# A change to a kernel

A Trainium2 kernel in raw Bass. Each change is traced through the code before it is run; then its result is given, and at the end why.

## The inputs

From the reference program:

~~~python
kernel_name = 'mk_gnn_ffn_d2_gnn_r8_2bf898'
~~~

The reference program's inputs, by name, type and shape:

~~~text
x: float32 [6250, 256]
src: int32 [106250]
dst: int32 [106250]
edge_attr_3: float32 [106250, 3]
L0_gnn_W: float32 [256, 256]
L0_gnn_a_src: float32 [8, 32]
L0_gnn_a_dst: float32 [8, 32]
L0_gnn_edge_W: float32 [256, 3]
L0_gnn_edge_b: float32 [256]
L0_gnn_bias: float32 [256]
L0_ffn_W_fx: float32 [256, 512]
L0_ffn_b_fx: float32 [512]
L0_ffn_W_x: float32 [256, 512]
L0_ffn_b_x: float32 [512]
L0_ffn_W_slice: float32 [64, 64]
L0_ffn_b_slice: float32 [64]
L0_ffn_W_q: float32 [64, 64]
L0_ffn_W_k: float32 [64, 64]
L0_ffn_W_v: float32 [64, 64]
L0_ffn_W_out: float32 [512, 256]
L0_ffn_b_out: float32 [256]
L0_ffn_temperature: float32 [1, 8, 1, 1]
L1_gnn_W_u: float32 [8, 256]
L1_gnn_b_u: float32 [8]
L1_gnn_W_v: float32 [8, 256]
L1_ffn_Wr: float32 [256, 8]
L1_ffn_br: float32 [8]
L1_ffn_ln_g: float32 [8, 256]
L1_ffn_ln_b: float32 [8, 256]
L1_ffn_W1: float32 [8, 256, 1024]
L1_ffn_b1: float32 [8, 1024]
L1_ffn_W2: float32 [8, 1024, 256]
L1_ffn_b2: float32 [8, 256]
~~~

## The kernel

This version passes the check below. Parts that the changes do not touch are left out, as marked.

~~~python
import numpy as np
import concourse.bass as bass
from concourse import mybir
from contextlib import ExitStack
F32 = mybir.dt.float32
BF16 = mybir.dt.bfloat16
I32 = mybir.dt.int32
ALU = mybir.AluOpType
ACT = mybir.ActivationFunctionType
AX = mybir.AxisListType.X
N = 6250
E = 106250
D = 256
H = 8
HD = D // H
# ... lines 16 to 18 left out
Q = 128
# ... lines 20 to 22 left out
C = 4
# ... lines 24 to 29 left out
MW = D + H
CMAX = (E // C + 3 * QT + 6 * WIN) // 4 * 4
# ... lines 32 to 36 left out
X = 8
# ... lines 38 to 45 left out
    def link(self, ins, wait=True):
        ins.then_inc(self.sem, 1)
        self.n += 1
        if wait:
            self.wait()
    def wait(self, n=None):
# ... lines 52 to 58 left out
def take(eng, sem):
    eng.wait_ge(sem, 1)
    eng.sem_inc(sem, -1)
def over(ap, axis, n):
    a = ap.unsqueeze(axis)
    shape = list(a.shape)
    shape[axis] = n
    return a.broadcast_to(shape)
# ... lines 67 to 78 left out
    def sb(self, name, shape, dt=F32):
        return self.stack.enter_context(self.nc.sbuf_tensor(name, shape, dt))
# ... lines 81 to 85 left out
class Norm:
# ... lines 87 to 90 left out
    def tile(self, v, t, x):
        return v.bn_stats(self.st[:, bass.ds(t, 1), :].rearrange("p a c -> p (a c)"), x.rearrange("p a c -> p (a c)"))
    def statistics(self, eng, v, x):
        n = self.unroll
        with eng.Fori(0, self.nt // n) as u:
            for r in range(n):
                self.tile(v, n * u + r, x[:, bass.ds(n * u + r, 1), :])
    def variance(self, v, ch, done, ts=slice(None)):
        st = self.st[:, ts, :]
        a, b, rstd, nbias = (ap[:, ts] for ap in (self.a, self.b, self.rstd, self.nbias))
        ch.link(v.tensor_tensor(a, st[:, :, 1], st[:, :, 4], ALU.subtract))
# ... lines 102 to 107 left out
    def scales(self, v, ch, done, ts=slice(None)):
# ... lines 109 to 111 left out
def sort_nodes(nc, K, ins, dr):
    with ExitStack() as stack:
        m = Mem(nc, stack)
        J, R, RB, W, GT, PG, B = 2, 10, 5, 10, 10, 5, 2
# ... lines 116 to 203 left out
        with nc.Block() as block:
            @block.sync
            def _(sp):
# ... lines 207 to 221 left out
                def kept(u):
                    for r in range(W):
                        sp.wait_ge(row_ok, W * u + (r + 1))
                        for l in lanes:
                            sp.dma_start(rows0[l, bass.ds(W * u + r, 1), :].rearrange("p a c -> p (a c)"), row[l, r % RB, :]).then_inc(row_out[r % RB], 16)
                            sp.dma_start(own0[l, bass.ds(W * u + r, 1), 0:RW].rearrange("p a c -> p (a c)"), row[l, r % RB, :]).then_inc(row_out[r % RB], 16)
# ... lines 228 to 240 left out
            def _(pool):
# ... lines 242 to 272 left out
                for t in range(NT):
# ... lines 274 to 277 left out
                    pool.indirect_dma_start(out=drow[:, t % R, :], out_offset=None, in_=dview,
                                            in_offset=bass.IndirectOffsetOnAxis(ap=blk_i[:, t:t + 1], axis=0)
# ... lines 280 to 283 left out
            def _(dve):
# ... lines 285 to 330 left out
                v.tensor_tensor(deg[:, 0:NT - 1], rpf[:, 1:NT], rpf[:, 0:NT - 1], ALU.subtract)
                dve.wait_ge(next_in, 16)
                ch.link(v.tensor_tensor(deg[:, NT - 1:NT], following[:], rpf[:, NT - 1:NT], ALU.subtract))
                ch.link(v.tensor_scalar(bkt[:], deg[:], float(NB - 1), None, ALU.min))
                v.tensor_tensor(hot, over(bkt[:], 2, NB), over(K["iota64"][0:P, :], 1, NT), ALU.is_equal).then_inc(hot_ok, 1)
# ... lines 336 to 344 left out
                ch.link(v.tensor_tensor(exc[:].rearrange(flat), exc[:].rearrange(flat), tots, ALU.subtract))
                ch.link(v.tensor_tensor(rank[:], rank[:], exc[:].rearrange("p b t -> p t b"), ALU.add))
                ch.link(v.tensor_tensor(rank[:], rank[:], hot, ALU.mult))
                ch.link(v.reduce_sum(posf[:], rank[:], axis=AX))
# ... lines 349 to 352 left out
                for g in range(NT // PG):
# ... lines 354 to 356 left out
                    v.tensor_tensor(at_q[:, b, :, :], over(iota_q[:], 1, PG), over(pq[:, ts], 2, Q), ALU.is_equal)
                    ch.link(v.tensor_tensor(at_t[:, b, :, :], over(iota_q[:, 0:QT], 1, PG), over(tq[:, ts], 2, QT), ALU.is_equal))
                    for k, val in enumerate((node, rpf, deg)):
                        last = v.tensor_tensor(vals[:, b, :, k, :], at_t[:, b, :, :], over(val[:, ts], 2, QT), ALU.mult)
# ... lines 361 to 368 left out
                ch.link(v.reduce_max(dmax[:], pD[0:QT, :], axis=AX))
# ... lines 370 to 379 left out
                v.tensor_scalar(dmax[:], cf[:], float(WIN), float(WIN), ALU.max, ALU.subtract)
# ... lines 381 to 391 left out
                ch.link(v.scalar_tensor_tensor(aim[:], pC[:, 0, 0:QT], 3.0, spare[:], ALU.add, ALU.subtract))
# ... lines 393 to 400 left out
            def _(act):
# ... lines 402 to 408 left out
                s.activation(wx[:, :, D:D + 2 * H], pW[:, :, 0:2 * H], ACT.Copy).then_inc(wx_ok, 1)
# ... lines 410 to 412 left out
                def normed(u, r):
                    tc = bass.ds(W * u + r, 1)
                    s.activation(xn[:, r % 2, :], x[:, tc, :].rearrange("p a c -> p (a c)"), ACT.Identity,
                                 bias=nbias[:, tc], scale=rstd[:, tc]).then_inc(xn_ok, 1)
                def turned(u, r):
                    act.wait_ge(t_ok, W * u + (r + 1))
                    s.activation(xnT[:, r % 2, :, :], pT[r % 2][:, :, 0:P], ACT.Copy).then_inc(xnT_ok, 1)
                def rows(u, r, early):
# ... lines 421 to 424 left out
                    s.activation(row[:, r % RB, :], pH[r % 2][:, 0:RW], ACT.Copy).then_inc(row_ok, 1)
# ... lines 426 to 505 left out
def own_rows(pool, K, dr, dall, t, own_in):
    pool.indirect_dma_start(out=dall[:, t, :], out_offset=None, in_=dr["own0"],
                            in_offset=bass.IndirectOffsetOnAxis(ap=K["pt"][:, t, 0:1], axis=0)).then_inc(own_in, 16)
def windows(nc, K, ins, dr, m, dall, ew, recT, ew_in, own_in):
# ... lines 510 to 529 left out
    to_slots = lambda at: dr["slots"][:, bass.ds(at, WIN), :].rearrange("q a c -> q (a c)")
# ... lines 531 to 545 left out
    def store(eng, who, mine):
# ... lines 547 to 549 left out
        piece = lambda to, of, put: eng.dma_start(dr["slots"][:, bass.ds(to, S3), :], chunks[:, bass.ds(of, S3), :]).then_inc(put, 16)
        n = len(mine)
        def heads(g):
            eng.wait_ge(masked, g + 1)
            at = [place(GT * g + r) for r in mine]
            for r, (to, by) in zip(mine, at):
                piece(to, WIN * (GT * g + r), first3[who][g % 2])
            return at
        def ends(g, at):
            eng.wait_ge(first3[who][g % 2], 16 * n * (g // 2 + 1))
            for r, (to, by) in zip(mine, at):
                piece(to + by, by + WIN * (GT * g + r), last3[who])
        before = heads(0)
        for g in range(1, GS):
            at = heads(g)
# ... lines 565 to 568 left out
    with nc.Block() as block:
        @block.gpsimd
        def _(pool):
# ... lines 572 to 575 left out
            for t in range(QT):
                pool.indirect_dma_start(out=flat(win[:, t, :, :]), out_offset=None, in_=dr["rec"],
                                        in_offset=bass.IndirectOffsetOnAxis(ap=idx0[:, t:t + 1], axis=0)).then_inc(win_in[t // GT], 16)
            for t in range(FIRST):
                own_rows(pool, K, dr, dall, t, own_in)
            with pool.Fori(0, count(pool)) as f:
                pool.wait_ge(midx_ok, f + 1)
                pool.sem_inc(pace, 1)
                pool.indirect_dma_start(out=flat(more[:]), out_offset=None, in_=dr["rec"],
                                        in_offset=bass.IndirectOffsetOnAxis(ap=midx[:, 0:1], axis=0)).then_inc(more_in, 16)
# ... lines 586 to 597 left out
        def _(dve):
# ... lines 599 to 605 left out
            v.tensor_copy(bxb, over(bx, 2, Q)).then_inc(bxb_ok, 1)
# ... lines 607 to 609 left out
            for k in range(2):
                v.tensor_tensor(g3(wc[:, k, :]), g3(pW[k][:]), over(temp, 2, G), ALU.mult)
            wx.link(v.tensor_tensor(g3(bc[:]), g3(pB[:]), over(bsl, 1, FH), ALU.add))
            wx.link(v.tensor_tensor(g3(bc[:]), g3(bc[:]), over(temp[0:Q, :], 2, G), ALU.mult))
            for g in range(GS):
# ... lines 615 to 617 left out
                ch.link(v.tensor_tensor(mk[:], over(K["iota64"][:, 0:WIN * C], 1, GT), over(K["deg"][:, ts], 2, WIN * C), ALU.is_ge))
# ... lines 619 to 621 left out
            dve.sem_inc(stored, 1)
            t0 = dve.value_load(K["wt"][0:1, QT + 1:QT + 2], min_val=0, max_val=QT - 1)
            with dve.Fori(0, QT - t0) as u:
                t = nc.s_assert_within(u + t0, 0, QT - 1)
                lo = dve.value_load(K["wt"][0:1, bass.ds(t, 1)], min_val=0, max_val=WMAX - 1)
                hi = dve.value_load(K["wt"][0:1, bass.ds(t + 1, 1)], min_val=1, max_val=WMAX)
                tc = bass.ds(t, 1)
                v.memset(kcur[:], float(WIN * C)).then_inc(kset, 1)
                with dve.Fori(lo, hi) as f:
                    dve.wait_ge(kset, u + 1)
                    dve.sem_inc(pace, 1)
                    dve.wait_ge(stored, f + 1)
                    dve.sem_inc(pace, 1)
                    xc = Chain(dve, xch, 6 * f)
                    xc.link(v.tensor_tensor(shift[:], kcur[:], K["cap"][:, tc], ALU.min))
                    v.tensor_scalar(midx[:], K["rp"][:, tc], shift[:], float(E - 1), ALU.add, ALU.min).then_inc(midx_ok, 1)
                    xc.link(v.tensor_tensor(left[:], K["deg"][:, tc], shift[:], ALU.subtract))
                    xc.link(v.tensor_scalar(mmk[:], K["iota64"][:, 0:WIN * C], left[:], float(N), ALU.is_ge, ALU.mult))
                    xc.link(v.scalar_tensor_tensor(mdest[:], shift[0:1, :], 1.0 / C, K["ct"][0:1, tc], ALU.mult, ALU.add))
                    xc.link(v.tensor_scalar(kcur[:], kcur[:], float(WIN * C), None, ALU.add))
                    dve.wait_ge(more_in, 16 * f + 16)
                    dve.sem_inc(pace, 1)
                    xc.link(v.tensor_tensor(more[:, :, 0], more[:, :, 0], mmk[:], ALU.max))
                    dve.sem_inc(more_ok, 1)
        @block.scalar
        def _(act):
            act.dma_start(wxT, ins["L0_ffn_WxT"].rearrange("(h c) i -> c h i", c=G)).then_inc(w_in, 16)
            act.dma_start(wsl, ins["L0_ffn_W_slice"]).then_inc(w_in, 16)
            act.dma_start(bx, ins["L0_ffn_b_x"].rearrange("(h c) -> c h", c=G), allow_slow_non_contiguous=True).then_inc(w_in, 16)
            act.dma_start(bsl, ins["L0_ffn_b_slice"].unsqueeze(0).broadcast_to([Q, G])).then_inc(w_in, 16)
            act.dma_start(temp, ins["L0_ffn_temperature"].rearrange("a h b c -> a (h b c)").broadcast_to([128, FH])).then_inc(w_in, 16)
            act.dma_start(K["gb"][:], ins["L0_gnn_bias"].unsqueeze(0).broadcast_to([Q, D])).then_inc(w_in, 16)
            act.wait_ge(ew_zero, 1)
            for j in range(C):
                act.dma_start(ew[4 * j + 1:4 * j + 4, j, :], ins["L0_gnn_edge_WT"]).then_inc(ew_in, 16)
                act.dma_start(ew[REC:REC + 1, j, :], ins["L0_gnn_edge_b"].unsqueeze(0)).then_inc(ew_in, 16)
            store(act, "act", range(GT // 2))
            act.sem_inc(all_put, 1)
        @block.sync
        def _(sp):
            at = lambda ap: sp.value_load(ap, min_val=0, max_val=CMAX - WIN)
            to = at(K["end"][:])
            sp.wait_ge(tail_ok, 1)
            sp.dma_start(to_slots(to), flat(tailw[:])).then_inc(tail_out, 16)
            store(sp, "sp", range(GT // 2, GT))
            sp.wait_ge(tail_out, 16)
            sp.wait_ge(all_put, 1)
            t0 = sp.value_load(K["wt"][0:1, QT + 2:QT + 3], min_val=0, max_val=QT - 1)
            with sp.Fori(0, QT - t0) as f:
                t = nc.s_assert_within(f + t0, 0, QT - 1)
                to = sp.value_load(K["dc"][0:1, bass.ds(t, 1)], min_val=0, max_val=CMAX + S3 * (QT - 1))
                sp.dma_start(dr["slots"][:, bass.ds(to, S3), :], chunks[:, bass.ds(WIN * t + S3, S3), :]).then_inc(mid_out, 16)
                sp.wait_ge(mid_out, 16 * f + 16)
                sp.sem_inc(pace, 1)
            with sp.Fori(0, count(sp)) as f:
                sp.wait_ge(more_ok, f + 1)
                sp.sem_inc(pace, 1)
                to = at(mdest[:])
                sp.dma_start(to_slots(to), flat(more[:])).then_inc(more_out, 16)
                sp.wait_ge(more_out, 16 * f + 16)
                sp.sem_inc(stored, 1)
def graph(nc, K, ins, dr, layer):
    first_layer = layer == 0
    vscale = layer == 1
    rows_d, xk = dr[f"rows{layer}"], K["x"]
    L = f"g{layer}_"
    with ExitStack() as stack:
        m = Mem(nc, stack)
        if first_layer:
            dall = m.sb(L + "dall", [Q, QT, RX])
            ew = m.sb(L + "ew", [128, C, D])
            recT = m.sb(L + "recT", [128, Q])
            ew_in = m.sem(L + "ew_in")
            own_in = m.sem(L + "own_in")
            with ExitStack() as s2:
                windows(nc, K, ins, dr, Mem(nc, s2), dall, ew, recT, ew_in, own_in)
        R = 4
# ... lines 699 to 706 stand in the diff
        den = m.sb(L + "den", [Q, H])
        pA = m.ps(L + "pA", [Q, 512])
        pp = m.ps(L + "pp", [Q, 512])
        if first_layer:
            LW = HD + 2
            prod = m.sb(L + "prod", [Q, C * H, LW])
            pE = m.ps(L + "pE", [Q, C * D])
            pRT = m.ps(L + "pRT", [REC, 512])
            gb, norm = K["gb"], K["norm0"]
        else:
            sdst, norm, wr, raw = K["sdst"], K["norm1"], K["wr"], K["raw"]
            fin = m.sb(L + "fin", [Q, D])
            turned = m.sb(L + "turned", [128, 2, Q])
            pT = m.ps(L + "pT", [128, 2, 256])
            pG = m.ps(L + "pG", [Q, 512])
        S = lambda n: m.sem(L + n)
# ... lines 723 to 729 stand in the diff
        by_chunk_head = lambda ap: ap.rearrange("p a c (h w) -> p (a c) h w" if first_layer else "p a c (w h) -> p (a c) h w", h=H)
        sums = pA[:, 0:MW]
        def bounds(eng, t):
            return (eng.value_load(K["ct"][0:1, bass.ds(t, 1)], min_val=0, max_val=CMAX - 2 * WIN),
                    eng.value_load(K["lt"][0:1, bass.ds(t, 1)], min_val=2, max_val=CMAX - WIN))
        def by_tile(eng, body, end):
            def tile(t, lo, last):
                body(t, lo, True, False, False)
                with eng.Fori(lo + 1, last) as i:
                    body(t, i, False, False, False)
                body(t, last, False, True, isinstance(t, int) and t == QT - 1)
                return last
            tile(0, 0, bounds(eng, 0)[1])
            with eng.Fori(1, QT - 1) as t:
                tile(t, *bounds(eng, t))
            end(tile(QT - 1, *bounds(eng, QT - 1)))
        with nc.Block() as block:
            @block.sync
            def _(sp):
                n2 = groups(sp, K)
                def load(u, r):
                    sp.dma_start(recs[:, r, :], dr["slots"][:, bass.ds(4 * u + r, 1), :].rearrange("q a c -> q (a c)").bitcast(F32)).then_inc(rec_in[r], 16)
                def relay(u, r):
                    sp.wait_ge(rows_in[r], 16 * C * (u + 1))
                    sp.sem_inc(rows_ok, 1)
                for r in range(R):
                    load(0, r)
                if not first_layer:
                    sp.dma_start(wr[:], ins["L1_ffn_Wr"].rearrange("(k p) e -> p k e", p=128)).then_inc(wr_in, 16)
                with sp.Fori(0, n2 + (2 if first_layer else 1)) as u:
                    for r in range(R):
                        relay(u, r)
                        if first_layer:
                            sp.wait_ge(recT_ok, 4 * u + (r + 1))
                            sp.sem_inc(pace, 1)
                        load(u + 1, r)
                if first_layer:
                    for r in range(R):
                        sp.wait_ge(rec_in[r], 16 * (n2 + 3))
                        sp.sem_inc(pace, 1)
                else:
                    for r in range(R):
                        relay(n2 + 1, r)
            @block.gpsimd
            def _(pool):
                n2 = groups(pool, K)
                def gather(u, first):
                    for r in range(R):
                        pool.wait_ge(rec_in[r], 16 * u + 16)
                        pool.sem_inc(pace, 1)
                        if not first:
                            pool.wait_ge(msg_ok, 4 * (u - 1) + (r + 1))
                            pool.sem_inc(pace, 1)
                        for j in range(C):
                            pool.indirect_dma_start(out=rows[:, r, j, :], out_offset=None, in_=rows_d,
                                                    in_offset=bass.IndirectOffsetOnAxis(ap=recs[:, r, 4 * j:4 * j + 1].bitcast(I32), axis=0)
                                                    ).then_inc(rows_in[r], 16)
                gather(0, True)
                spread = QT - FIRST + 1 if first_layer else 1
                for u in range(1, spread):
                    pool.wait_ge(own_in, 16 * (FIRST + u - 1))
                    own_rows(pool, K, dr, dall, FIRST + u - 1, own_in)
                    gather(u, False)
                with pool.Fori(spread, n2 + 2) as u:
                    gather(u, False)
            @block.tensor
            def _(pe):
                t_ = nc.tensor
                n2 = groups(pe, K)
                def transpose(u, r):
                    first = isinstance(u, int) and u == 0 and r == 0
                    u, r = u + r // R, r % R
                    pe.wait_ge(rec_in[r], 16 * u + 16)
                    if not first:
                        pe.sem_inc(pace, 1)
                        pe.wait_ge(recT_ok, 4 * u + r)
# ... lines 806 to 814 left out
                def aggregate(i, b):
                    pe.wait_ge(msg_ok, i + 1)
                    pe.sem_inc(pace, 1)
                    pe.wait_ge(acc_ok, i + 1)
                    pe.sem_inc(pace, 1)
                    for j in range(C):
                        of = msg[:, b, j, :] if isinstance(b, int) else row_of(msg[:, b, j, :])
                        last = t_.matmul(sums, K["ident"][:], of, start=False, stop=(j == C - 1), skip_group_check=True)
                    last.then_inc(agg_ok, 1)
                def group(u, first):
                    for r in range(R):
                        if not (first and r < 2):
                            aggregate(4 * u + (r - 2), r % 2)
                        encode(4 * u + (r + 1), False)
                        transpose(u, r + 2)
                def turn(t):
                    pe.wait_ge(x_ok, t + 1)
                    pe.sem_inc(pace, 1)
                    for k in range(2):
                        last = t_.transpose(pT[:, k, 0:Q], fin[:, k * 128:(k + 1) * 128], K["ident"][:])
                    last.then_inc(turn_ok, 1)
                def route(t):
                    pe.wait_ge(turned_ok, t + 1)
                    pe.sem_inc(pace, 1)
                    pe.wait_ge(kept, t + 1)
                    pe.sem_inc(pace, 1)
                    for k in range(2):
                        last = t_.matmul(pG[:, 0:X], turned[:, k, :], wr[:, k, :], start=(k == 0), stop=(k == 1))
                    last.then_inc(routed, 1)
                def body(t, i, opens, closes, ends):
                    before = closes and not (isinstance(t, int) and t == 0)
                    if before:
                        turn(t - 1)
                    aggregate(i, bass.ds(i % 2, 1))
                    if before:
                        route(t - 1)
                def end(i):
                    turn(QT - 1)
                    route(QT - 1)
                pe.wait_ge(w_zero, 2)
                t_.matmul(sums, K["ident"][:], accf[:], start=True, stop=True).then_inc(agg_ok, 1)
                if first_layer:
                    pe.wait_ge(ew_in, 32 * C)
                    transpose(0, 0)
                    encode(0, True)
                    transpose(0, 1)
                    peeled(pe, n2 + 2, group)
                    aggregate(4 * n2 + 6, 0)
                    aggregate(4 * n2 + 7, 1)
                else:
                    t_.matmul(pG[:, 0:X], K["ident"][:], K["ident"][:, 0:X], start=True, stop=True).then_inc(routed, 1)
                    pe.sem_inc(turn_ok, 1)
                    pe.wait_ge(wr_in, 16)
                    by_tile(pe, body, end)
            @block.scalar
            def _(act):
                s = nc.scalar
                def record():
                    take(act, recT_ps)
                    s.activation(recT[0:REC, :], pRT[:, 0:Q], ACT.Copy).then_inc(recT_ok, 1)
                def lanes(t, i, opens):
                    to = prod[:].rearrange("p (c h) w -> p c h w", h=H)
                    if opens:
                        act.wait_ge(own_in, 16 * (t + 1))
                        act.sem_inc(pace, 1)
                        s.activation(to[:, :, :, HD + 1], over(row_of(dall[:, bass.ds(t, 1), D + H:RW]), 1, C), ACT.Copy)
                    take(act, rows_ok)
                    s.activation(to[:, :, :, HD], rows[:, bass.ds(i % R, 1), :, D:MW].rearrange("p a c w -> p (a c) w"), ACT.Copy).then_inc(lane_ok, 1)
                def clear(keeps):
                    take(act, agg_ok)
                    if keeps:
                        s.activation(accf[:], sums, ACT.Copy).then_inc(acc_kept, 1)
                    s.activation(sums, sums, ACT.Copy, scale=0.0).then_inc(acc_ok, 1)
                def keep_last():
                    take(act, agg_ok)
                    s.activation(accf[:], sums, ACT.Copy).then_inc(last_ok, 1)
                def move(t):
                    act.wait_ge(x_ok, t + 1)
                    act.sem_inc(pace, 1)
                    s.activation(row_of(xk[:, bass.ds(t, 1), :]), fin[:], ACT.Copy).then_inc(moved, 1)
                def flip(t):
                    act.wait_ge(turn_ok, t + 2)
                    act.sem_inc(pace, 1)
                    s.activation(turned[:], pT[:, :, 0:Q], ACT.Copy).then_inc(turned_ok, 1)
                def keep(t):
                    act.wait_ge(routed, t + 2)
                    act.sem_inc(pace, 1)
                    s.activation(row_of(raw[:, bass.ds(t + 1, 1), :]), pG[:, 0:X], ACT.Copy).then_inc(kept, 1)
                def body(t, i, opens, closes, ends):
                    start = isinstance(t, int) and t == 0
                    if first_layer:
                        record()
                    take(act, dd_ok)
                    if first_layer:
                        s.activation(by_chunk_head(msg[:, bass.ds(i % 2, 1), :, :])[:, :, :, HD], dd[:, 0:C * H].rearrange("p (c h) -> p c h", h=H), ACT.Exp)
                    s.activation(pp[:, 0:C * H], dd[:, 0:C * H], ACT.Exp).then_inc(pp_ok, 1)
                    if first_layer:
# ... lines 912 to 930 stand in the diff
                        s.activation(cs[:], dd[:, C * H:], ACT.Exp).then_inc(cs_ok, 1)
                    if closes and not start:
                        move(t - 1)
                        flip(t - 1)
                    if opens and not start:
                        keep(t - 2)
                if first_layer:
                    act.wait_ge(w_zero, 2)
                    record()
                    record()
                    lanes(0, 0, True)
                if vscale:
                    act.sem_inc(moved, 1)
                def end(i):
                    if first_layer:
                        keep_last()
                    else:
                        keep(QT - 2)
                        move(QT - 1)
                        flip(QT - 1)
                        keep(QT - 1)
                by_tile(act, body, end)
            @block.vector
            def _(dve):
                v = nc.vector
                v.memset(al[:], 0.0).then_inc(w_zero, 1)
                v.memset(accf[:], 0.0).then_inc(w_zero, 1)
                dve.wait_ge(w_zero, 2)
                heads = lambda ap: ap.rearrange("p (c h) -> p c h", h=H)
                def products(t, opens):
                    if opens:
                        dve.wait_ge(own_in, 16 * (t + 1))
                        dve.sem_inc(pace, 1)
                    take(dve, enc_ok)
                    own = row_of(dall[:, bass.ds(t, 1), 0:D])
                    to = prod[:, :, 0:HD].rearrange("p (c h) w -> p c h w", h=H)
                    v.scalar_tensor_tensor(to, pE[:].rearrange("p (c h w) -> p c h w", c=C, h=H), 0.0, over(by_head(own), 1, C), ALU.max, ALU.mult).then_inc(cch, 1)
                def released():
                    dve.wait_ge(cch, 1)
                    dve.sem_inc(enc_free, 1)
                def messages(i):
                    b2, b4 = bass.ds(i % 2, 1), bass.ds(i % R, 1)
                    if first_layer:
                        to, of, by = by_chunk_head(msg[:, b2, :, :])[:, :, :, 0:HD], by_chunk_head(rows[:, b4, :, 0:D]), over(heads(pp[:, 0:C * H]), 3, HD)
                    else:
                        chans = lambda ap: ap.rearrange("p a c (w h) -> p (a c) w h", h=H)
                        to, of, by = chans(msg[:, b2, :, :]), chans(rows[:, b4, :, 0:MW]), over(heads(pp[:, 0:C * H]), 2, HD + 1)
                    v.tensor_tensor(to, of, by, ALU.mult).then_inc(msg_ok, 1)
                def rescale():
                    take(dve, agg_ok)
                    take(dve, cs_ok)
                    v.tensor_tensor(by_head(sums), by_head(sums), over(cs[:], 2, HD + 1), ALU.mult).then_inc(acc_ok, 1)
                def finish(t):
                    fc = Chain(dve, fch, (5 if first_layer else 4) * t)
                    fc.link(v.tensor_scalar(den[:], by_head(accf[:])[:, :, HD], 1e-10, None, ALU.max))
                    fc.link(v.reciprocal(den[:], den[:]))
                    if first_layer:
                        to = row_of(xk[:, bass.ds(t, 1), :])
                        fc.link(v.tensor_tensor(by_head(to), by_head(accf[:])[:, :, 0:HD], over(den[:], 2, HD), ALU.mult))
                        fc.link(v.tensor_tensor(to, to, row_of(dall[:, bass.ds(t, 1), RW:RX]), ALU.add))
                        fc.link(v.tensor_tensor(to, to, gb[:], ALU.add))
                        norm.tile(v, t, xk[:, bass.ds(t, 1), :]).then_inc(x_ok, 1)
                    else:
                        dve.wait_ge(moved, t + 1)
                        dve.sem_inc(pace, 1)
                        dve.wait_ge(turn_ok, t + 1)
                        dve.sem_inc(pace, 1)
                        fc.link(v.tensor_tensor(heads(fin[:]), heads(accf[:, 0:D]), over(den[:], 1, HD), ALU.mult))
                        fc.link(v.tensor_tensor(fin[:], fin[:], row_of(xk[:, bass.ds(t, 1), :]), ALU.add))
# ... lines 1000 to 1006 stand in the diff
                        ch.link(v.reduce_sum(sc, prod[:], axis=AX))
                    else:
                        ch = Chain(dve, cch)
                        take(dve, rows_ok)
                        ch.link(v.tensor_tensor(heads(sc), rows[:, bass.ds(i % R, 1), :, MW:RW].rearrange("p a c w -> p (a c) w"),
# ... lines 1012 to 1021 stand in the diff
                            take(dve, acc_kept)
                            finish(t - 1)
                        if not ends:
                            products(t + 1 if closes else t, closes)
                        take(dve, pp_ok)
                        messages(i)
                        if not ends:
                            released()
                        return
                    take(dve, pp_ok)
                    messages(i)
                    if opens:
                        take(dve, acc_kept)
                        if not start:
                            finish(t - 1)
                    else:
                        rescale()
                def end(i):
                    if not first_layer:
                        take(dve, agg_ok)
                        v.tensor_copy(accf[:], sums).then_inc(last_ok, 1)
                    take(dve, last_ok)
                    finish(QT - 1)
                if first_layer:
                    products(0, True)
                    released()
                by_tile(dve, body, end)
def paired(eng, n, body):
    body(0, True, False)
    with eng.Fori(1, n - 1) as u:
        body(u, False, False)
    body(n - 1, False, True)
def slice_ffn(nc, K, ins, dr):
    with ExitStack() as stack:
        m = Mem(nc, stack)
        INNER = FH * G
        NU = QT // 2
        x1 = K["x"]
        swT = m.sb("f_swT", [128, 4, QT, Q])
        norm = K["norm0"]
        wfx = m.sb("f_wfx", [128, 2, INNER])
        wout = m.sb("f_wout", [G, FH, D])
        wc, bc = K["wc"], K["bc"]
        w_in = m.sem("f_w_in")
        mm = m.sb("f_mm", [128, 4, D])
        bfx = m.sb("f_bfx", [1, INNER])
        wqkv = m.sb("f_wqkv", [G, 3, G])
        bout = m.sb("f_bout", [128, D])
        flat = lambda ap: ap.rearrange("p a c -> p (a c)")
        with ExitStack() as s2:
            m2 = Mem(nc, s2)
            T = lambda n: m2.sem("f0_" + n)
            vch = T("vch"); stats = T("stats"); sq = T("sq"); done = T("done")
            with nc.Block() as block:
                @block.sync
                def _(sp):
                    sp.dma_start(wfx[:], ins["L0_ffn_W_fx"].rearrange("(k p) o -> p k o", p=128)).then_inc(w_in, 16)
                    sp.dma_start(wout[:], ins["L0_ffn_W_out"].rearrange("(h c) o -> c h o", c=G)).then_inc(w_in, 16)
                    sp.dma_start(bfx[:], ins["L0_ffn_b_fx"].unsqueeze(0)).then_inc(w_in, 16)
                    for q, nm in enumerate("qkv"):
                        sp.dma_start(wqkv[:, q, :], ins["L0_ffn_W_" + nm]).then_inc(w_in, 16)
                @block.scalar
                def _(act):
                    act.wait_ge(stats, 1)
                    nc.scalar.activation(norm.rstd[:], norm.rstd[:], ACT.Sqrt).then_inc(sq, 1)
                @block.vector
                def _(dve):
                    v = nc.vector
                    ch = Chain(dve, vch)
                    ch.link(v.memset(norm.a[:], 0.0))
                    norm.variance(v, ch, stats)
                    dve.wait_ge(sq, 1)
                    norm.scales(v, ch, done)
                    dve.wait_ge(done, 1)
        st = m.sb("f_sums", [128, 4, D + 1])
        with ExitStack() as s2:
# ... lines 1098 to 1113 left out
            with nc.Block() as block:
                @block.tensor
                def _(pe):
                    t_ = nc.tensor
                    def turn(u, r):
                        pe.wait_ge(xn_ok, W * u + (r + 1))
                        if not (isinstance(u, int) and u == 0 and r == 0):
# ... lines 1121 to 1157 left out
                def _(act):
                    s = nc.scalar
                    def normed(u, r, early):
                        tc = bass.ds(W * u + r, 1)
# ... lines 1162 to 1166 left out
                    def turned(u, r):
                        act.wait_ge(t_ok, W * u + (r + 1))
                        s.activation(xnT[:, r % 2, :, :], pT[:, :, 0:Q], ACT.Copy).then_inc(xnT_ok, 1)
                    def keep(u, r):
# ... lines 1171 to 1173 left out
                        s.activation(swT[:, :, bass.ds(t, 1), :].rearrange("p k a c -> p (k a) c"), pS[:, :, 0:Q], ACT.Copy).then_inc(swT_ok, 1)
# ... lines 1175 to 1197 left out
                def _(dve):
                    v = nc.vector
                    v.memset(xn[:, :, D:D + 1], 1.0).then_inc(one, 1)
                    def front(u, r, early):
# ... lines 1202 to 1209 left out
                        ch.link(v.reduce_max(top[:, b, :], g3(lg[:, b, :]), axis=AX))
                        v.tensor_tensor(g3(lg[:, b, :]), g3(lg[:, b, :]), over(top[:, b, :], 2, G), ALU.subtract).then_inc(sub_ok, 1)
                    def back(u, r, early):
# ... lines 1213 to 1216 left out
                        ch.link(v.reduce_sum(den[:, b, :], g3(lg[:, b, :]), axis=AX))
# ... lines 1218 to 1221 left out
                        v.tensor_tensor(g3(sw[:, b, :]), g3(lg[:, b, :]), over(den[:, b, :], 2, G), ALU.mult).then_inc(sw_ok, 1)
# ... lines 1223 to 1232 left out
        with ExitStack() as s2:
# ... lines 1234 to 1255 left out
            with nc.Block() as block:
# ... lines 1257 to 1303 left out
                def _(dve):
# ... lines 1305 to 1324 left out
                    ch.link(v.reduce_max(red[:], g3(pq[:]), axis=AX))
                    v.tensor_tensor(g3(at[:]), g3(pq[:]), over(red[:], 2, G), ALU.subtract).then_inc(exp_in, 1)
                    dve.wait_ge(exp_out, 1)
                    ch.link(v.reduce_sum(red[:], g3(at[:]), axis=AX))
                    ch.link(v.reciprocal(red[:], red[:]))
                    v.tensor_tensor(g3(at[:]), g3(at[:]), over(red[:], 2, G), ALU.mult).then_inc(toP, 1)
# ... lines 1331 to 1337 left out
                    v.tensor_tensor(mm[:].rearrange("p (a b) c -> p a b c", a=2), pM[:].rearrange("p a (b c) -> p a b c", b=2),
                                    over(over(bout[:], 1, 2), 1, 2), ALU.add)
        with ExitStack() as s2:
# ... lines 1341 to 1354 left out
            with nc.Block() as block:
# ... lines 1356 to 1362 left out
                def _(pool):
                    nc.gpsimd.memset(bu[:], 0.0).then_inc(init, 1)
                    for t in range(QT):
                        q = QL if t == QT - 1 else Q
                        pool.wait_ge(row_ok, t + 1)
                        pool.indirect_dma_start(out=dr["rows1"], out_offset=bass.IndirectOffsetOnAxis(ap=K["pt"][0:q, t, 0:1], axis=0),
# ... lines 1369 to 1404 left out
                def _(act):
# ... lines 1406 to 1416 left out
                    def turned(t):
# ... lines 1418 to 1420 left out
                        s.activation(xnT[:, t % 2, :, :], pT[t % 2][:, :, 0:Q], ACT.Copy).then_inc(xnT_ok, 1)
# ... lines 1422 to 1457 left out
def experts(nc, K, ins, dr, out):
    with ExitStack() as stack:
# ... lines 1460 to 1471 left out
        with ExitStack() as s2:
# ... lines 1473 to 1523 left out
            with nc.Block() as block:
                @block.sync
                def _(sp):
# ... lines 1527 to 1529 left out
                    for to, nm in ((gl, "L1_ffn_ln_g"), (bl, "L1_ffn_ln_b"), (b1, "L1_ffn_b1")):
                        sp.dma_start(to[:], ins[nm].rearrange("e (k p) -> p e k", p=128), allow_slow_non_contiguous=True).then_inc(w2_in, 16)
# ... lines 1532 to 1562 left out
                def _(act):
# ... lines 1564 to 1575 left out
                    for j, (g, k) in enumerate(lists):
                        act.wait_ge(at_ok, j + 1)
                        for i in range(GT):
                            last = s.activation(at_hi[:, j % B, i, :], at_hi[:, j % B, i, :], ACT.Copy, scale=code[k][:, GT * g + i:GT * g + i + 1])
                        last.then_inc(coded, 1)
                @block.vector
                def _(dve):
# ... lines 1583 to 1593 left out
                    v.tensor_tensor(lg[:], raw, over(norm1.rstd[:], 2, X), ALU.mult)
                    ch.link(v.tensor_tensor(tmp[:], over(pW[:, 0:X], 1, QT), over(norm1.nbias[:], 2, X), ALU.mult))
                    ch.link(v.tensor_tensor(tmp[:], tmp[:], over(br[:], 1, QT), ALU.add))
# ... lines 1597 to 1603 left out
                    for k in range(2):
                        ch.link(v.reduce_max(best[k][:], src[:], axis=AX))
                        ch.link(v.tensor_tensor(tmp[:], src[:], over(best[k][:], 2, X), ALU.is_lt))
                        ch.link(v.scalar_tensor_tensor(tmp[:], tmp[:], float(X), over(iota_e[:], 1, QT), ALU.mult, ALU.add))
                        ch.link(v.tensor_reduce(pick[:], tmp[:], AX, ALU.min))
                        ch.link(v.tensor_tensor(hot[k][:], over(iota_e[:], 1, QT), over(pick[:], 2, X), ALU.is_equal))
# ... lines 1610 to 1613 left out
                    v.tensor_tensor(best[1][:], best[1][:], best[0][:], ALU.subtract).then_inc(e_in, 1)
# ... lines 1615 to 1626 left out
                    ch.link(v.tensor_tensor(exc[:].rearrange(fl), exc[:].rearrange(fl), tot.rearrange(fl), ALU.subtract))
                    ch.link(v.reduce_sum(cnt[:], tot, axis=AX))
# ... lines 1629 to 1632 left out
                    ch.link(v.tensor_tensor(shift[:], ends[:], tiles[:], ALU.subtract))
                    ch.link(v.scalar_tensor_tensor(shift[:], shift[:], float(Q), exc[:, :, 0], ALU.mult, ALU.subtract))
                    ch.link(v.tensor_tensor(exc[:], exc[:], over(shift[:], 2, QT), ALU.add))
                    ch.link(v.tensor_tensor(rank[:], rank[:], exc[:].rearrange("p e t -> p t e"), ALU.add))
                    for k in range(2):
                        ch.link(v.tensor_tensor(tmp[:], rank[:], hot[k][:], ALU.mult))
                        ch.link(v.reduce_sum(posf[:], tmp[:], axis=AX))
# ... lines 1640 to 1644 left out
                    for j, (g, k) in enumerate(lists):
# ... lines 1646 to 1648 left out
                        v.tensor_tensor(at_hi[:, j % B, :, :], over(iota_q[:, 0:MT], 1, GT), over(hi[k][:, ts], 2, MT), ALU.is_equal).then_inc(at_ok, 1)
                        v.tensor_tensor(at_lo[:, j % B, :, :], over(iota_q[:], 1, GT), over(lo[k][:, ts], 2, Q), ALU.is_equal).then_inc(low_ok, 1)
                    ch.link(v.tensor_tensor(own[:], over(iota_t[:], 2, X), over(ends[0:1, :], 1, MT), ALU.is_ge))
                    ch.link(v.reduce_sum(ownf[:], own[:], axis=AX))
# ... lines 1653 to 1665 left out
                def _(pool):
# ... lines 1667 to 1674 left out
                    for t in range(QT):
                        q = QL if t == QT - 1 else Q
                        pool.indirect_dma_start(out=out, out_offset=bass.IndirectOffsetOnAxis(ap=K["pt"][0:q, t, 0:1], axis=0),
                                                in_=x3[0:q, t, :], in_offset=None).then_inc(x_out, 16)
                    pool.wait_ge(x_out, 16 * QT)
        with ExitStack() as s2:
# ... lines 1681 to 1707 left out
            def expert(eng, t):
                return eng.value_load(owner[0:1, bass.ds(t, 1)], min_val=0, max_val=X - 1)
            with nc.Block() as block:
                @block.sync
                def _(sp):
                    def weights(u, b):
                        e = expert(sp, 2 * u + b)
                        sp.dma_start(w1[:, b, :, :], ins["L1_ffn_W1"][bass.ds(e, 1), :, :].rearrange("a (k p) h -> p (a k) h", p=128)).then_inc(w1_in[b], 16)
# ... lines 1716 to 1725 left out
                def _(pool):
                    n = last_pair(pool)
                    def load(u, b):
                        t = 2 * u + b
                        if not (isinstance(t, int) and t < 2):
# ... lines 1731 to 1735 left out
                        if not (isinstance(t, int) and t == 0):
                            pool.sem_inc(pace, 1)
                        pool.indirect_dma_start(out=xs[:, b, :], out_offset=None, in_=dr["tok"],
                                                in_offset=bass.IndirectOffsetOnAxis(ap=at[b][:, 0:1], axis=0)).then_inc(x_in[b], 16)
                    def add(u, first, left):
                        for b in range(2):
# ... lines 1742 to 1749 left out
                            pool.indirect_dma_start(out=out, out_offset=bass.IndirectOffsetOnAxis(ap=goal_b[b][:, 0:1], axis=0),
# ... lines 1751 to 1762 left out
                def _(pe):
                    t_ = nc.tensor
                    def rows_turn(u, b):
                        t = 2 * u + b
                        pe.wait_ge(x_in[b], 16 * u + 16)
                        if not (isinstance(t, int) and t == 0):
# ... lines 1769 to 1773 left out
                    def hidden(u, b):
                        t = 2 * u + b
                        early = isinstance(t, int) and t < 2
# ... lines 1777 to 1788 left out
                    def outputs(t, b, e):
                        if not (isinstance(t, int) and t < 2):
                            pe.wait_ge(ys_ok, t - 1)
                            pe.sem_inc(pace, 1)
                        for k in range(KC):
# ... lines 1794 to 1796 left out
                            last = t_.matmul(pY[b][:], hT[:, b, k, :], w2[:, bass.ds(e, 1), k, :].rearrange("p a h -> p (a h)"), start=(k == 0), stop=(k == KC - 1))
# ... lines 1798 to 1811 left out
                def _(act):
                    s = nc.scalar
                    act.dma_start(b2.rearrange("q e h -> q (e h)"), ins["L1_ffn_b2"].rearrange("e h -> (e h)").unsqueeze(0).broadcast_to([Q, X * D])).then_inc(b_in, 16)
                    def affine(t, b):
                        e = expert(act, t)
                        act.wait_ge(xT_ps, t + 1)
                        if not (isinstance(t, int) and t < 2):
                            act.sem_inc(pace, 1)
                            act.wait_ge(h_ok, 2 * t - 2)
                        for k in range(2):
                            last = s.activation(xT[:, b, k, :], pX[:, k, :], ACT.Identity, bias=bl[:, bass.ds(e, 1), k], scale=gl[:, bass.ds(e, 1), k])
                        last.then_inc(xT_ok, 1)
                    def units(t, b):
                        e = expert(act, t)
                        if not (isinstance(t, int) and t < 2):
                            act.wait_ge(y_ok, t - 1)
                            act.sem_inc(pace, 1)
                        for c in range(2):
                            act.wait_ge(h_ok, 2 * t + (c + 1))
                            act.sem_inc(pace, 1)
                            for j in range(HK):
                                last = s.activation(hT[:, b, c * HK + j, :], pH[b][c][:, j, :], ACT.Gelu, bias=b1[:, bass.ds(e, 1), c * HK + j])
# ... lines 1834 to 1846 left out
                def _(dve):
                    v = nc.vector
                    def keep(u, b):
                        t = 2 * u + b
                        dve.wait_ge(x_in[b], 16 * u + 16)
                        if not (isinstance(u, int) and u == 0):
                            dve.sem_inc(pace, 1)
                        tc = bass.ds(t, 1)
# ... lines 1855 to 1857 left out
                        if not (isinstance(t, int) and t == 0):
                            dve.sem_inc(pace, 1)
                        v.scalar_tensor_tensor(wgt[:, b:b + 1], xs[:, b, D + 1:D + 2], first_of[:, tc], wsec[:, b:b + 1], ALU.mult, ALU.add).then_inc(kept, 1)
                        v.tensor_copy(at[b][:], lst[:, bass.ds(t + 2, 1)]).then_inc(at_ok, 1)
                    def group(u, first, last_group):
                        for b in range(2):
# ... lines 1864 to 1871 left out
                            v.tensor_tensor(ys[:, b, :], pY[b][:], flat(b2[:, bass.ds(e, 1), :]), ALU.add).then_inc(sch, 1)
# ... lines 1873 to 1941 left out
~~~

## The check

Each version is built for the chip and then run in the instruction-level simulator with its race detector on. The run must end, and the outputs must be finite and agree with the reference within bounds. A version can fail by a data race, a semaphore race, a deadlock, NaN or inf, wrong values, a read of memory that it has not written, or a refusal by the build. The simulator fills memory that was never written with NaN and refuses most reads of bytes that still belong to an earlier tile.

## Change 1, to the kernel above

~~~diff
--- before.py
+++ after.py
@@ -699,8 +699,7 @@
         recs = m.sb(L + "recs", [Q, R, REC])
         rows = m.sb(L + "rows", [Q, R, C, RW])
         msg = m.sb(L + "msg", [Q, 2, C, MW])
-        al = m.sb(L + "al", [Q, (C + 1) * H])
-        mx = m.sb(L + "mx", [Q, H])
+        al = m.sb(L + "al", [Q, 2, (C + 1) * H])
         dd = m.sb(L + "dd", [Q, (C + 1) * H])
         cs = m.sb(L + "cs", [Q, H])
         accf = m.sb(L + "accf", [Q, MW])
@@ -723,7 +722,7 @@
         rec_in = [S(f"rec_in{r}") for r in range(R)]; rows_in = [S(f"rows_in{r}") for r in range(R)]
         rows_ok = S("rows_ok"); w_zero = S("w_zero"); pace = S("pace"); cch = S("cch"); fch = S("fch")
         recT_ps = S("recT_ps"); recT_ok = S("recT_ok"); enc_ok = S("enc_ok"); enc_free = S("enc_free"); lane_ok = S("lane_ok")
-        dd_ok = S("dd_ok"); pp_ok = S("pp_ok"); cs_ok = S("cs_ok"); last_ok = S("last_ok"); prev_ok = S("prev_ok"); acc_kept = S("acc_kept"); msg_ok = S("msg_ok"); acc_ok = S("acc_ok"); agg_ok = S("agg_ok"); x_ok = S("x_ok")
+        dd_ok = S("dd_ok"); pp_ok = S("pp_ok"); cs_ok = S("cs_ok"); last_ok = S("last_ok"); acc_kept = S("acc_kept"); msg_ok = S("msg_ok"); acc_ok = S("acc_ok"); agg_ok = S("agg_ok"); x_ok = S("x_ok")
         wr_in = S("wr_in"); turn_ok = S("turn_ok"); turned_ok = S("turned_ok"); routed = S("routed"); kept = S("kept"); moved = S("moved")
         row_of = lambda ap: ap.rearrange("p a h -> p (a h)")
         by_head = lambda ap: ap.rearrange("p (h w) -> p h w" if first_layer else "p (w h) -> p h w", h=H)
@@ -912,19 +911,16 @@
                         if not ends:
                             lanes(t + 1 if closes else t, i + 1, closes)
                         if opens:
-                            s.activation(al[:, C * H:], mx[:], ACT.Copy).then_inc(prev_ok, 1)
                             clear(not start)
                         else:
                             take(act, agg_ok)
                             s.activation(cs[:], dd[:, C * H:], ACT.Exp).then_inc(cs_ok, 1)
-                            s.activation(al[:, C * H:], mx[:], ACT.Copy).then_inc(prev_ok, 1)
                             take(act, cs_ok)
                             of = by_head(sums)
                             for h in range(H):
                                 last = s.activation(of[:, h, :], of[:, h, :], ACT.Copy, scale=cs[:, h:h + 1])
                             last.then_inc(acc_ok, 1)
                         return
-                    s.activation(al[:, C * H:], mx[:], ACT.Copy)
                     if opens:
                         clear(True)
                     else:
@@ -1000,7 +996,8 @@
                         norm.tile(v, t, fin[:].unsqueeze(1)).then_inc(x_ok, 1)
                 def body(t, i, opens, closes, ends):
                     start = isinstance(t, int) and t == 0
-                    sc = al[:, 0:C * H]
+                    of, to = row_of(al[:, bass.ds(i % 2, 1), :]), row_of(al[:, bass.ds((i + 1) % 2, 1), :])
+                    sc, mx = of[:, 0:C * H], to[:, C * H:]
                     if first_layer:
                         ch = Chain(dve, cch, 1)
                         take(dve, lane_ok)
@@ -1012,10 +1009,8 @@
                                                 over(row_of(sdst[:, bass.ds(t, 1), :]), 1, C), ALU.add))
                     ch.link(v.scalar_tensor_tensor(sc, sc, 0.2, sc, ALU.mult, ALU.max))
                     n = C if opens else C + 1
-                    if first_layer and not (isinstance(i, int) and i == 0):
-                        take(dve, prev_ok)
-                    ch.link(v.reduce_max(mx[:], al[:, 0:n * H].rearrange("p (c h) -> p h c", h=H), axis=AX))
-                    v.tensor_tensor(heads(dd[:, 0:n * H]), heads(al[:, 0:n * H]), over(mx[:], 1, n), ALU.subtract).then_inc(dd_ok, 1)
+                    ch.link(v.reduce_max(mx, of[:, 0:n * H].rearrange("p (c h) -> p h c", h=H), axis=AX))
+                    v.tensor_tensor(heads(dd[:, 0:n * H]), heads(of[:, 0:n * H]), over(mx, 1, n), ALU.subtract).then_inc(dd_ok, 1)
                     dve.sem_inc(cch, -(ch.base + ch.n))
                     if first_layer:
                         if closes and not start:
~~~

### Trace

1. The diff, in order.
- Hunk 1: `al` grows from [Q, 40] to [Q, 2, 40] fp32 (C=4, H=8), and the [Q, 8] buffer `mx` disappears. Per partition that adds 160 B and frees 32 B.
- Hunk 2: the semaphore `prev_ok` goes.
- Hunk 3 (scalar engine): the copies of `mx` into `al[:, C*H:]` go from both first-layer branches and from the second-layer path, with the two `.then_inc(prev_ok, 1)`.
- Hunk 4 (vector engine): `of` is slot i%2 of `al` and `to` is slot (i+1)%2. `sc` is `of[:, 0:32]` and `mx` is `to[:, 32:40]`.
- Hunk 5 (vector engine): `take(dve, prev_ok)` goes. The max and the subtraction into `dd` use the slices.

2. Does the running maximum reach the right body? Body 0 writes its scores to slot 0, columns 0:32, and its max to slot 1, columns 32:40. Body 1 has n=5 and reads slot 1, columns 0:40: its own scores plus the max of body 0. It writes its max to slot 0, columns 32:40, which body 2 reads. The index steps by one inside a tile (`lo`, then `Fori(lo + 1, last)`, then `last`), so parity alternates even at a dynamic start. An opening body has n=C and ignores columns 32:40. The data flow is right.

3. Could the reduction overwrite its own input? Input and output are in different slots for every i. `v.memset(al[:], 0.0)` covers both slots, and `dve.wait_ge(w_zero, 2)` follows it. Within the vector engine, the max is written through `ch.link(...)`, which waits, so the subtraction sees it. The next body starts its own chain later. Nothing is uninitialised or stale here.

4. Are the operands legal? `row_of` on `al[:, bass.ds(i % 2, 1), :]` gives [Q, 40], the form already used with `msg` and `dall`. All operands are fp32 in SBUF, and all start at partition 0. Growth is 128 B per partition, so space needs no sum. No remaining printed line uses `prev_ok` or the old `mx`.

5. What else did `prev_ok` order? In the first layer, the old scalar body i-1 of the middle kind ran:
- `take(act, dd_ok)`, then Exp of `dd[:, 0:32]` into `msg`, then Exp into `pp` with `pp_ok`;
- `lanes(t, i, ...)`, which increments `lane_ok`;
- `take(act, agg_ok)`;
- `s.activation(cs[:], dd[:, C * H:], ACT.Exp).then_inc(cs_ok, 1)`;
- the copy with `prev_ok`.

The old vector body i took `prev_ok` before writing `dd`. The copy came after the Exp of `dd[:, 32:40]` on a queue that the Trainium skill's PSUM page calls strict FIFO for ScalarE. That wait therefore also protected `dd`, which has a single slot.

6. Does another wait keep vector body i from overwriting `dd[:, 32:40]` while scalar body i-1 reads it? Take tile 0, i-1=1, i=2; bodies 1 and 2 are both non-opening because `lt` has min_val=2.
- Vector body 1 writes `dd[:, 0:40]` and increments `dd_ok`. It then runs `products(...)` for the next chunk, takes `pp_ok`, runs `messages(1)` and `released()`.
- Vector body 2 takes `lane_ok`. The matching increment is in `lanes(0, 2, False)`, issued by scalar body 1 before `take(act, agg_ok)` and before the `cs` Exp.
- Vector body 2 then runs reduce_sum, the 0.2 max, reduce_max, and the write of `dd[:, 0:40]`, with only `cch` waits between them.

So `lane_ok` and `pp_ok` both come from scalar instructions earlier than the `cs` read.

7. Could the tensor engine close it indirectly? `products` in vector body 1 takes `enc_ok` for the encoding of chunk 2. In `group`, the encoding of chunk k+1 follows `aggregate(k-2)`, which waits for `acc_ok` at k-1, incremented by scalar body k-2. For chunk i this reaches scalar body i-3 at most; for chunk 2 no aggregate precedes it at all. The read in body i-1 is not covered. The omitted encode lines cannot depend on scalar body i-1 through `enc_free` or `recT_ok`: vector `released()` of an earlier body raises the former, and `record()` stands at the start of a scalar body.

8. Does the wait on `agg_ok` help? Scalar body 1 takes the result of `aggregate(0)`, which needs `msg_ok` 1 and `acc_ok` 1. That holds the scalar read back behind the matmuls of chunk 0, and places no limit on vector body 2. `cs_ok` is taken in the first layer by the scalar engine itself (`take(act, cs_ok)`); `rescale()` is only in the second layer. The following `acc_ok` is awaited by the tensor engine, not the vector engine. No path runs from the `cs` Exp of body 1 to the `dd` write of body 2.

9. How often? A middle body followed by a middle or closing body leaves the pair open each time. A close followed by an open does not touch columns 32:40, since n=C. The next non-opening body is behind a `lane_ok` from a scalar body later than that read, so that boundary is closed.

10. Second layer: vector `rescale()` takes `cs_ok` before the next body's `dd` write, and an opening body's `dd[:, 0:32]` read is closed by `pp_ok`. The removed copy there had no semaphore. The `msg` slot reuse at distance two still closes: scalar body i-1 takes the `agg_ok` of chunk i-2 before the `pp_ok` of body i. The vector engine takes `pp_ok` before `messages(i)`.

11. Weighing: the slot rotation itself is sound. The removed `prev_ok` wait was the only edge ordering the first layer's write of `dd[:, 32:40]` after the scalar engine's read of the previous correction term. The missing order exists already at bodies 1 and 2, whatever the timing. Wrong scale factors could also follow, but the race detector should meet the unordered pair first. No deadlock or build fault was found.

Verdict before the run: it fails with a data race (chance of passing: 5 in 100).

### Result

The version failed with a data race.

~~~text
RaceCondition: Single-core race (core 0)
WRITE(g0_dd) without proper synchronization with prior op READ(g0_dd) which is Activation instruction #226, but this WRITE is only synchronized with Activation instructions through #225.
Prior Instruction I-6347 : ACT Activation out=[dt.float32@g0_cs_set:[[8, 128], [1, 8]]] in=[dt.float32@g0_dd_set+32:[[40, 128], [1, 8]], 0, 1, 0] func=ActivationFunctionType.Exp  update:S[g0_cs_ok]++1
Current Instruction I-6863 : DVE TensorTensor wait:S[g0_cch]>=4 out=[dt.float32@g0_dd_set:[[40, 128], [1, 40]]] in=[dt.float32@g0_al_set:R[DVE_tmp_6844][[80, 128], [1, 40]], dt.float32@g0_al_set:R[DVE_tmp_6860][[80, 128], [0, 5], [1, 8]]] op=AluOpType.subtract  update:S[g0_dd_ok]++1
~~~

## Trying a fix

Steps 5 to 8 found this fault. Activation #226 is the `g0_cs` Exp reading `g0_dd` at +32; the DVE subtraction I-6863 overwrites all 40 columns, ordered only through #225. One repair is to signal that read's completion to the vector engine, without restoring the `mx` copy.

~~~diff
--- before.py
+++ after.py
@@ -723,5 +723,5 @@
         rows_ok = S("rows_ok"); w_zero = S("w_zero"); pace = S("pace"); cch = S("cch"); fch = S("fch")
         recT_ps = S("recT_ps"); recT_ok = S("recT_ok"); enc_ok = S("enc_ok"); enc_free = S("enc_free"); lane_ok = S("lane_ok")
-        dd_ok = S("dd_ok"); pp_ok = S("pp_ok"); cs_ok = S("cs_ok"); last_ok = S("last_ok"); acc_kept = S("acc_kept"); msg_ok = S("msg_ok"); acc_ok = S("acc_ok"); agg_ok = S("agg_ok"); x_ok = S("x_ok")
+        dd_ok = S("dd_ok"); pp_ok = S("pp_ok"); cs_ok = S("cs_ok"); last_ok = S("last_ok"); dd_free = S("dd_free"); acc_kept = S("acc_kept"); msg_ok = S("msg_ok"); acc_ok = S("acc_ok"); agg_ok = S("agg_ok"); x_ok = S("x_ok")
         wr_in = S("wr_in"); turn_ok = S("turn_ok"); turned_ok = S("turned_ok"); routed = S("routed"); kept = S("kept"); moved = S("moved")
         row_of = lambda ap: ap.rearrange("p a h -> p (a h)")
@@ -912,4 +912,5 @@
                             lanes(t + 1 if closes else t, i + 1, closes)
                         if opens:
+                            act.sem_inc(dd_free, 1)
                             clear(not start)
                         else:
@@ -917,4 +918,5 @@
                             s.activation(cs[:], dd[:, C * H:], ACT.Exp).then_inc(cs_ok, 1)
                             take(act, cs_ok)
+                            act.sem_inc(dd_free, 1)
                             of = by_head(sums)
                             for h in range(H):
@@ -1011,4 +1013,6 @@
                     n = C if opens else C + 1
                     ch.link(v.reduce_max(mx, of[:, 0:n * H].rearrange("p (c h) -> p h c", h=H), axis=AX))
+                    if first_layer and not (isinstance(i, int) and i == 0):
+                        take(dve, dd_free)
                     v.tensor_tensor(heads(dd[:, 0:n * H]), heads(of[:, 0:n * H]), over(mx, 1, n), ALU.subtract).then_inc(dd_ok, 1)
                     dve.sem_inc(cch, -(ch.base + ch.n))
~~~

The take of `cs_ok` holds `dd_free` until the Exp has completed, and the vector engine takes `dd_free` before overwriting `dd`. Every scalar body gives one and every vector body after the first takes one, so dynamic tile bounds keep the count. The next increment follows `dd_ok`, hence the earlier take. The wait cycle matches the passing kernel's, and the semaphore count returns to its old value. The remaining risk is a fault in the rotation that this race hid. Chance of passing: 91 in 100.

The patched version passed the check.

The pass confirms that the two-slot `al` works without the copy once the `dd` write waits for the Exp; it was not run on a chip. The patch cures the fault. It brings back a wait in place of the removed one: after a non-opening body, the subtraction again stands behind the previous scalar body's `take(act, agg_ok)`. The scores could run ahead of that wait before the change as well; now `reduce_max` can too. Giving `dd` two slots by `i % 2` should be another mend, since the `lane_ok` that vector body i takes comes from scalar body i-1, after the Exp of body i-2. The opening body's increment only keeps the count.

## Why change 1 failed

The rule, from the detector's message and the Trainium skill's architecture page, is that accesses of two engines to the same SBUF bytes, at least one of them a write, need an order made by semaphores, directly or through other engines. Before the change, `take(dve, prev_ok)` followed a copy issued after the Exp and so gave it. A chip would be exposed too: the engines run in parallel, and a late Exp can read the next correction and scale the sums wrongly.

The trace in hindsight. The verdict was right. Steps 5 and 6 decided it: `prev_ok` also guarded `dd`, and `lane_ok` and `pp_ok` precede the `cs` Exp. One sentence of step 10 is false as placed: in a non-opening body of the second layer the scalar engine takes no `agg_ok`. The vector engine's `rescale()` in body i-1 takes the one of chunk i-2, before `messages(i)`, so the `msg` slot is still safe. The sentence holds for the first layer. Step 7 partly rests on the left-out encode lines; the reported race shows no hidden wait closed the pair. The pass of the patched version, which keeps the two-slot `al` and leaves the copies of `mx` out, supports steps 2 to 4 and the conclusion of step 10 in the simulator.

To carry over. When an instruction and its semaphore are removed because their own buffer no longer needs them, list every earlier read or write that the wait also covered, directly or through other engines. For each one that conflicts with a later access on the waiting side, check that another chain of waits still orders the pair.
